# Completion semaphores and waits for the indirect scatter of token rows into the expert regions

A Trainium2 kernel in raw Bass, reviewed for correctness before it was run.

## The reference

~~~python
import numpy as np
import jax
import jax.numpy as jnp
def _softmax(x, axis=-1):
    return jax.nn.softmax(x, axis=axis)
def _gelu(x):
    return jax.nn.gelu(x, approximate=True)
def _silu(x):
    return jax.nn.silu(x)
def _sigmoid(x):
    return jax.nn.sigmoid(x)
def _layernorm(x, axis=-1, eps=1e-05):
    m = jnp.mean(x, axis=axis, keepdims=True)
    v = jnp.var(x, axis=axis, keepdims=True)
    return (x - m) / jnp.sqrt(v + eps)
def _scatter_add(tgt, idx, src, axis=0):
    return tgt.at[idx].add(src)
def _segment_sum(src, seg, n):
    return jax.ops.segment_sum(src, seg, n)
kernel_name = 'mk_metaformer_d1_conv_nchw256_r4_fcadaa'
def setup_inputs(seed: int=0):
    np.random.seed(seed)
    _w = jnp.asarray
    def _rec_inputs():
        import jax
        import jax.numpy as jnp
        _gk = jax.random.key(seed)
        x = -0.0003929 + 0.9999 * jax.random.normal(jax.random.fold_in(_gk, 1), (64, 64, 16, 16), jnp.float32)
        return x
    x = _rec_inputs()
    def _L0_conv_setup():
        import jax, jax.numpy as jnp
        import numpy as np
        A_BIT = 4
        W_BIT = 4
        EPS = 1e-05
        def _ste_round(x, n):
            return x + jax.lax.stop_gradient(jnp.round(x * n) / n - x)
        def quant_act(x):
            n = float(2 ** A_BIT - 1)
            return _ste_round(jnp.clip(x, 0.0, 1.0), n)
        def quant_weight(w):
            n = float(2 ** W_BIT - 1)
            t = jnp.tanh(w)
            t = t / (2.0 * jnp.max(jnp.abs(t))) + 0.5
            return 2.0 * _ste_round(t, n) - 1.0
        def batchnorm(x, gamma, beta):
            mean = jnp.mean(x, axis=(0, 2, 3), keepdims=True)
            var = jnp.var(x, axis=(0, 2, 3), keepdims=True)
            xn = (x - mean) * jax.lax.rsqrt(var + EPS)
            return xn * gamma[None, :, None, None] + beta[None, :, None, None]
        def conv3x3(x, w):
            return jax.lax.conv_general_dilated(x, w, window_strides=(1, 1), padding=((1, 1), (1, 1)), dimension_numbers=('NCHW', 'OIHW', 'NCHW'))
        key = jax.random.key(seed)
        kx, kw1, kw2 = jax.random.split(key, 3)
        N, C, H, W = (64, 64, 16, 16)
        fan = C * 9
        inp = {'x': jax.random.normal(kx, (N, C, H, W), dtype=jnp.float32), 'gamma1': jnp.ones((C,), jnp.float32), 'beta1': jnp.zeros((C,), jnp.float32), 'w1': jax.random.normal(kw1, (C, C, 3, 3), jnp.float32) / np.sqrt(fan), 'gamma2': jnp.ones((C,), jnp.float32), 'beta2': jnp.zeros((C,), jnp.float32), 'w2': jax.random.normal(kw2, (C, C, 3, 3), jnp.float32) / np.sqrt(fan), 'pat': jnp.array([[0, 1, 0], [1, 1, 1], [0, 1, 0]], dtype=jnp.int32)}
        return inp
    _L0_conv_all = _L0_conv_setup()
    _L0_conv_in = {k: v for k, v in _L0_conv_all.items() if k in ('gamma1', 'beta1', 'w1', 'gamma2', 'beta2', 'w2', 'pat')}
    del _L0_conv_all
    def _L0_ffn_setup():
        import jax, jax.numpy as jnp
        import numpy as np
        N_EXPERTS = 8
        TOP_K = 2
        key = jax.random.key(seed)
        ks = jax.random.split(key, 5)
        B, T, C, E, H = (8, 512, 64, 8, 682)
        scale = 1.0 / np.sqrt(C)
        return {'x': jax.random.normal(ks[0], (B, T, C), dtype=jnp.float32), 'router_w': jax.random.normal(ks[1], (E, C), dtype=jnp.float32) * scale, 'w1': jax.random.normal(ks[2], (E, H, C), dtype=jnp.float32) * scale, 'w2': jax.random.normal(ks[3], (E, C, H), dtype=jnp.float32) * (1.0 / np.sqrt(H)), 'w3': jax.random.normal(ks[4], (E, H, C), dtype=jnp.float32) * scale}
    _L0_ffn_all = _L0_ffn_setup()
    _L0_ffn_in = {k: v for k, v in _L0_ffn_all.items() if k in ('router_w', 'w1', 'w2', 'w3')}
    del _L0_ffn_all
    return {'x': x, 'L0_conv_gamma1': _L0_conv_in['gamma1'], 'L0_conv_beta1': _L0_conv_in['beta1'], 'L0_conv_w1': _L0_conv_in['w1'], 'L0_conv_gamma2': _L0_conv_in['gamma2'], 'L0_conv_beta2': _L0_conv_in['beta2'], 'L0_conv_w2': _L0_conv_in['w2'], 'L0_conv_pat': _L0_conv_in['pat'], 'L0_ffn_router_w': _L0_ffn_in['router_w'], 'L0_ffn_w1': _L0_ffn_in['w1'], 'L0_ffn_w2': _L0_ffn_in['w2'], 'L0_ffn_w3': _L0_ffn_in['w3']}
def reference(x, L0_conv_gamma1, L0_conv_beta1, L0_conv_w1, L0_conv_gamma2, L0_conv_beta2, L0_conv_w2, L0_conv_pat, L0_ffn_router_w, L0_ffn_w1, L0_ffn_w2, L0_ffn_w3):
    import jax
    import jax.numpy as jnp
    def _L0_conv_ref(x, gamma1, beta1, w1, gamma2, beta2, w2, pat):
        import jax, jax.numpy as jnp
        import numpy as np
        A_BIT = 4
        W_BIT = 4
        EPS = 1e-05
        def _ste_round(x, n):
            return x + jax.lax.stop_gradient(jnp.round(x * n) / n - x)
        def quant_act(x):
            n = float(2 ** A_BIT - 1)
            return _ste_round(jnp.clip(x, 0.0, 1.0), n)
        def quant_weight(w):
            n = float(2 ** W_BIT - 1)
            t = jnp.tanh(w)
            t = t / (2.0 * jnp.max(jnp.abs(t))) + 0.5
            return 2.0 * _ste_round(t, n) - 1.0
        def batchnorm(x, gamma, beta):
            mean = jnp.mean(x, axis=(0, 2, 3), keepdims=True)
            var = jnp.var(x, axis=(0, 2, 3), keepdims=True)
            xn = (x - mean) * jax.lax.rsqrt(var + EPS)
            return xn * gamma[None, :, None, None] + beta[None, :, None, None]
        def conv3x3(x, w):
            return jax.lax.conv_general_dilated(x, w, window_strides=(1, 1), padding=((1, 1), (1, 1)), dimension_numbers=('NCHW', 'OIHW', 'NCHW'))
        m = pat.astype(jnp.float32)
        out = conv3x3(quant_act(batchnorm(x, gamma1, beta1)), quant_weight(w1) * m)
        out = conv3x3(quant_act(batchnorm(out, gamma2, beta2)), quant_weight(w2) * m)
        return out + x
    def _L0_ffn_ref(x, router_w, w1, w2, w3):
        import jax, jax.numpy as jnp
        import numpy as np
        N_EXPERTS = 8
        TOP_K = 2
        B, T, C = x.shape
        flat = x.reshape(-1, C)
        logits = flat @ router_w.T
        probs = jax.nn.softmax(logits, axis=-1)
        topk_probs, topk_idx = jax.lax.top_k(probs, TOP_K)
        topk_probs = topk_probs / (jnp.sum(topk_probs, axis=-1, keepdims=True) + 1e-09)
        onehot = jax.nn.one_hot(topk_idx, N_EXPERTS, dtype=flat.dtype)
        gates = jnp.einsum('nk,nke->ne', topk_probs, onehot)
        h1 = jnp.einsum('nc,ehc->neh', flat, w1)
        h3 = jnp.einsum('nc,ehc->neh', flat, w3)
        h = jax.nn.silu(h1) * h3
        y = jnp.einsum('neh,ech->nec', h, w2)
        out = jnp.einsum('ne,nec->nc', gates, y)
        return out.reshape(B, T, C)
    def _gn(v, G=32, eps=1e-05):
        B_, C_, H_, W_ = v.shape
        g = v.reshape(B_, G, C_ // G, H_, W_)
        m = jnp.mean(g, axis=(2, 3, 4), keepdims=True)
        s = jnp.var(g, axis=(2, 3, 4), keepdims=True)
        return ((g - m) / jnp.sqrt(s + eps)).reshape(v.shape)
    def _ln_c(v, eps=1e-06):
        m = jnp.mean(v, axis=1, keepdims=True)
        s = jnp.var(v, axis=1, keepdims=True)
        return (v - m) / jnp.sqrt(s + eps)
    def _ln_t(v, eps=1e-05):
        m = jnp.mean(v, axis=-1, keepdims=True)
        s = jnp.var(v, axis=-1, keepdims=True)
        return (v - m) / jnp.sqrt(s + eps)
    def _to_tokens(v):
        B_, C_, H_, W_ = v.shape
        return v.reshape(B_, C_, H_ * W_).transpose(0, 2, 1)
    def _from_tokens(t, like):
        B_, C_, H_, W_ = like.shape
        return t.transpose(0, 2, 1).reshape(B_, C_, H_, W_)
    x = x + _L0_conv_ref(_ln_c(x), L0_conv_gamma1, L0_conv_beta1, L0_conv_w1, L0_conv_gamma2, L0_conv_beta2, L0_conv_w2, L0_conv_pat)
    t = _to_tokens(x)
    t = t + _L0_ffn_ref(_ln_t(t), L0_ffn_router_w, L0_ffn_w1, L0_ffn_w2, L0_ffn_w3)
    x = _from_tokens(t, x)
    return x
_drawn_inputs = setup_inputs
def setup_inputs(seed=0):
    import zlib
    import numpy as np
    out = dict(_drawn_inputs(seed))
    spreads = {'L0_conv_gamma1': (1.0, 0.2),
     'L0_conv_beta1': (0.0, 0.1),
     'L0_conv_gamma2': (1.0, 0.2),
     'L0_conv_beta2': (0.0, 0.1)}
    factors = {}
    for name, (base, spread) in spreads.items():
        noise = np.random.default_rng([zlib.crc32(name.encode()), seed]).standard_normal(out[name].shape)
        drawn = base * np.exp(spread * noise) if base else spread * noise
        out[name] = jnp.asarray(drawn.astype(out[name].dtype))
    for name, factor in factors.items():
        out[name] = (out[name] * factor).astype(out[name].dtype)
    return out
~~~

## The kernel before

This version passed the check below.

Parts that the change does not touch are left out, as marked.

~~~python
from contextlib import ExitStack
import concourse.bass as bass
from concourse import mybir
ALU = mybir.AluOpType
ACT = mybir.ActivationFunctionType
AX = mybir.AxisListType
F32 = mybir.dt.float32
F32R = mybir.dt.float32r
BF16 = mybir.dt.bfloat16
I32 = mybir.dt.int32
ROUND = 1.5 * 2.0 ** 23
LEVELS = 15.0
NOT_CHOSEN = -1e30
def conv_moe_kernel(nc, x, gamma1, beta1, w1, gamma2, beta2, w2, pat, router_w, ew1, ew2, ew3, out):
    N, C, H, W = x.shape
    E, HID, _ = ew1.shape
    HW = H * W
    HALF = N // 2
    S = 512
    IMG = S // HW
    NS = HALF * HW // S
    G = S // 128
    GH = 2 * G
    NP = NS // 2
    GP = 2 * GH
    TOK = N * HW
    TAPS = 9
    ROW = C + 2
    T = 512
    TH = T // 2
    REG = TOK + T
    DUMMY = E * REG
    SNAPS = tuple(range(4, NS + 1))
    FULL = [(2 * TOK * n // NS - E * (T - 1)) // T // 4 * 4 for n in SNAPS]
    ROWS_AHEAD, ROWS_PER_TILE = 100, 3.8
    RING = 8
    NF = FULL[-1]
    NH = ((2 * TOK - NF * T) // TH + E - 1 + 1) // 2 * 2
    NT = NF + NH // 2
    HT = HID // 128
    HR = HID - HT * 128
    KT = HT + 1
    WST = (2 * HT + 1) * 128
    LV = len(SNAPS)
# ... lines 45 to 48 left out
    xs = nc.dram_tensor("expert_rows", [E * REG + TH, ROW], F32).ap()
    yout = nc.dram_tensor("result_rows", [2 * TOK, C], F32).ap()
    wsc = nc.dram_tensor("expert_w13", [E * 128, WST], F32).ap()
    w2sc = nc.dram_tensor("expert_w2", [E * 128, KT * C], F32).ap()
    with ExitStack() as ctx:
        def sb(name, shape, dt=F32):
            return ctx.enter_context(nc.sbuf_tensor(name, shape, dt))
        def sem(name):
            return ctx.enter_context(nc.semaphore(name))
        bank = [ctx.enter_context(nc.psum_tensor(f"bank{i}", [128, 512], F32)) for i in range(8)]
# ... lines 59 to 74 left out
        xb = sb("x_all", [128, NS * S])
        yb = sb("y_and_rows", [128, NS * GH * ROW])
        rows_all = yb[:, :].rearrange("p (s g r) -> p s g r", s=NS, g=GH)
        cb = sb("conv1_all", [128, NS * S])
        gb = sb("gamma_beta", [128, 4])
# ... lines 80 to 99 left out
        slot_f = sb("slot_f", [128, 2, GP])
        slot_all = sb("slot_all", [128, NS, 2 * GH], I32)
        token = sb("token_no", [128, GP])
        rw = sb("router_rows", [E, C])
        rwm = sb("router_mean", [E, 1])
        rwc = sb("router_centred", [E, 2, C])
        rwt = sb("router_T", [128, 2 * E])
        lg = sb("logits", [128, NS, GH, E])
        top2 = sb("second_minus_first", [128, NS, GH])
        ra = sb("route_a", [128, GP, E])
        rb = sb("route_b", [128, GP, E])
# ... lines 111 to 118 left out
        counts = bases[:, SNAPS[0] - 1:NS, :]
        gate = sb("gates", [128, 2, NS, GH])
        gsum = sb("gate_sum", [128, NS, GH])
        tm = sb("tile_map_work", [128, 8, LV, E])
        run = sb("tile_map_sums", [128, 2, 2 * LV * E])
# ... lines 124 to 205 left out
        rs_rdy = sem("row_squares_ready")
        rsd_rdy = sem("row_sd_ready")
        ch_rdy = sem("chosen_ready")
        pos_rdy = sem("positions_ready")
        slot_rdy = sem("slots_ready")
        scat = [sem(f"row_scatter{u}") for u in range(2)]
        rr_rdy = sem("router_rows_centred")
        rT2 = sem("router_turned")
        rwt_rdy = sem("router_T_ready")
        w_in = sem("w13_in")
        w2_in = sem("w2_in")
        w_zero = sem("w_zeroed")
        ws_rdy = sem("w_split_ready")
        wt_ps = sem("w_turned")
        wt_sb = sem("w_stacked")
        w_out = sem("w_out")
        ex_rdy = sem("exp_ready")
        ex_go = sem("exp_go")
        dummy_out = sem("dummy_out")
        map_rdy = sem("map_cols_ready")
        mapT_rdy = sem("map_turned")
        tmap_rdy = sem("tile_map_ready")
        ends_rdy = sem("region_ends_ready")
        pad_out = sem("pad_out")
        xr_in = [[sem(f"{n}_rows_in{u}") for u in range(2)] for n in ("tile", "second")]
        wt_in = [[sem(f"{n}_w_in{u}") for u in range(2)] for n in ("tile", "second")]
        split_rdy = sem("split_ready")
        xt_rdy = sem("xT_ready")
        xt_sb = sem("xT_copied")
        h1_rdy = sem("h1_ready")
        h3_rdy = sem("h3_ready")
        silu_rdy = sem("silu_ready")
        mul_rdy = sem("hidden_ready")
        w2_rdy = sem("w2_done")
        y_sb = sem("y_copied")
        ro_rdy = sem("rows_out_ready")
        yr_sb = sem("y_rows_ready")
        y_out = [sem(f"y_scatter{v}") for v in range(4)]
        yk_in = [sem(f"results_in{p}") for p in range(NP)]
        gate_rdy = sem("gates_ready")
        g0_rdy = sem("gated_first_ready")
        g2_rdy = sem("gated_second_ready")
        g1_rdy = sem("gated_sum_ready")
        fin_rdy = sem("sum_turned")
        o_rdy = sem("out_ready")
        o_out = sem("out_stored")
        passed = sem("passed")
        def wait_apart(eng, sem_, value):
            eng.wait_ge(sem_, value)
            eng.sem_inc(passed, 1)
        def stripe(t, s):
            return t[:, bass.ds(s * S, S)]
        def pipelined(eng, front, back, n):
            front(0, 0)
            front(1, 1)
            back(0, 0)
            front(2, 0)
            back(1, 1)
            with eng.Fori(1, n // 2 - 1) as turn:
                i = 2 * turn
                front(i + 1, 1)
                back(i, 0)
                front(i + 2, 0)
                back(i + 1, 1)
            front(n - 1, 1)
            back(n - 2, 0)
            back(n - 1, 1)
        def pairs(eng, step):
            step(0, first=True)
            with eng.Fori(1, NP - 2) as p:
                step(p)
            step(NP - 2, last=2)
            step(NP - 1, last=1)
        def tiles(eng, tile):
            for v in range(4):
                tile(v, v, (0, 0, 0), first=v == 0)
            with eng.Fori(1, NF // 4 - 1) as four:
                for v in range(4):
                    tile(4 * four + v, v, (0, 0, 0))
            tile(NF - 4, 0, (0, 0, 0))
            tile(NF - 3, 1, (0, 0, 0))
            tile(NF - 2, 2, (0, 0, 1))
            tile(NF - 1, 3, (0, 1, 1))
            with eng.Fori(NF // 4, NT // 4 - 1) as four:
                for v in range(4):
                    tile(4 * four + v, v, (1, 1, 1))
            tile(NT - 4, 0, (1, 1, 1))
            tile(NT - 3, 1, (1, 1, 1))
            tile(NT - 2, 2, (1, 1, 1), last=2)
            tile(NT - 1, 3, (1, 1, 1), last=1)
        conv_ps = [bank[0], bank[1]]
        w_bf = [bank[6 + k][:, 128:512].bitcast(BF16)[:, 0:TAPS * C] for k in range(2)]
        h1_ps, h3_ps, y_ps = bank[0:3], bank[3:6], bank[6]
        turn_ps = bank[7]
        def w_bank(b):
            return bank[6 + b % 2]
        cen_ps, bc_ps, var_ps = [bank[0:2], bank[2:4]], bank[4:6], bank[6:8]
        wmt_ps, wma_ps = bank[5][0:2, 0:C], bank[5][0:C, C:C + 2]
        sqs = [sq[:, :, :], cb[:, 0:2 * S].rearrange("p (u n) -> p u n", u=2)]
        rT_ps, lg_ps, pos_ps = bank[2:4], bank[4][:, 0:GP * E], bank[5][:, 0:(GP + 1) * E]
        fin_ps = [bank[0:2], bank[2:4]]
        def gate_of(k, p):
            return gate[:, k, 2 * p:2 * p + 2, :].rearrange("p a g -> p (a g)").unsqueeze(2).broadcast_to([128, GP, C])
        NSMALL = 2 + 1 + 1
        block = ctx.enter_context(nc.Block())
        @block.sync
        def _(sp):
            for p in range(NP):
                if p >= 2:
                    sp.wait_ge(x_in[p % 2], 32 * (p // 2))
                for h in range(2):
                    sp.dma_start(xb[64 * h:64 * h + 64, 2 * S * p:2 * S * (p + 1)]
                                 .rearrange("c (i p) -> c i p", i=2 * IMG), xv[h, p]).then_inc(x_in[p % 2], 16)
                if p == 1:
                    for k, w in enumerate((w1, w2)):
                        sp.dma_start(wc[:, k, :], w.rearrange("o i a b -> o (i a b)")).then_inc(small_in, 16)
                    sp.dma_start(pati[:], pat.rearrange("a b -> (a b)").partition_broadcast(C)).then_inc(small_in, 16)
                    sp.dma_start(rw[:], router_w).then_inc(small_in, 16)
            for k, v in enumerate((gamma1, beta1, gamma2, beta2)):
                for h in range(2):
                    sp.dma_start(gb[64 * h:64 * h + 64, k:k + 1],
                                 v.rearrange("(c a) -> c a", a=1)).then_inc(gb_in, 16)
            sp.wait_ge(const_v, 1)
            sp.dma_start(xs[DUMMY:DUMMY + TH, :].rearrange("(p g) c -> p g c", g=2),
                         pad_rows[:]).then_inc(dummy_out, 16)
            sp.wait_ge(w_zero, 1)
            def weights_in(e):
                for k, w in enumerate((ew1, ew3)):
                    we = w.rearrange("e h c -> e (h c)")
                    sp.dma_start(wr[:, k, :, :].rearrange("p t c -> p (t c)"),
                                 we[bass.ds(e, 1), 0:HT * 128 * C].rearrange("a (p n) -> (a p) n", p=128)
                                 ).then_inc(w_in, 16)
                    sp.dma_start(wt[TAIL3 * k:TAIL3 * k + HR, :],
                                 we[bass.ds(e, 1), HT * 128 * C:HID * C].rearrange("a (p n) -> (a p) n", p=HR)
                                 ).then_inc(w_in, 16)
            def weights2_in(e):
                sp.dma_start(wr2[:], ew2[bass.ds(e, 1), :, :].rearrange("a c h -> (a c) h")).then_inc(w2_in, 16)
            def weights_out(e):
                sp.dma_start(wsc[bass.ds(e * 128, 128), :], wstk[:].bitcast(F32)).then_inc(w_out, 16)
                sp.dma_start(w2sc[bass.ds(e * 128, 128), :], w2s[:].rearrange("p k c -> p (k c)")).then_inc(w_out, 16)
            weights_in(0)
            weights2_in(0)
            with sp.Fori(0, E - 1) as e:
                sp.wait_ge(ws_rdy, 2 * e + 2)
                weights_in(e + 1)
                sp.wait_ge(wt_sb, 4 * e + 4)
                weights2_in(e + 1)
                weights_out(e)
            sp.wait_ge(wt_sb, 4 * E)
            weights_out(E - 1)
            sp.wait_ge(dummy_out, 16)
            sp.wait_ge(tmap_rdy, 1)
            sp.wait_ge(w_out, 32 * E)
            def scattered(stripes):
                for u in range(2):
                    sp.wait_ge(scat[u], 16 * 2 * GH * ((stripes + 1 - u) // 2))
            def load_rows(j, u, two=0):
                sp.wait_ge(split_rdy, j + 1)
                n = T >> two
                for i in range(1 + two):
                    at = tmap[0:1, two, bass.ds(2 * j - 2 * NF + i if two else j, 1)]
                    src = sp.value_load(at, min_val=0, max_val=DUMMY if two else DUMMY - T)
                    sp.dma_start(xrow[u][:, 2 * i:2 * i + n // 128, :],
                                 xs[bass.ds(src, n), :].rearrange("(p g) c -> p g c", g=n // 128)
                                 ).then_inc(xr_in[i][u], 16)
            def load_weights(j, u, two=0, first=False):
                for i in range(1 + two):
                    at = tmap[0:1, 2 + two, bass.ds(2 * j - 2 * NF + i if two else j, 1)]
                    exp = sp.value_load(at, min_val=0, max_val=(E - 1) * 128)
                    if not first and i == 0:
                        sp.wait_ge(h1_rdy, KT * j - KT)
                    sp.dma_start(wbuf[i][u].bitcast(F32), wsc[bass.ds(exp, 128), :]).then_inc(wt_in[i][u], 16)
                    if not first and i == 0:
                        sp.wait_ge(w2_rdy, KT // 2 * j - KT // 2 + 2)
                    sp.dma_start(w2buf[i][u].rearrange("p k c -> p (k c)"), w2sc[bass.ds(exp, 128), :]
                                 ).then_inc(wt_in[i][u], 16)
            def pad(e):
                end = sp.value_load(ends[0:1, e:e + 1], min_val=0, max_val=DUMMY - TH)
                sp.dma_start(xs[bass.ds(end, TH), :].rearrange("(p g) c -> p g c", g=2), pad_rows[:]).then_inc(pad_out, 16)
            scattered(SNAPS[0])
            for u in range(2):
                load_rows(u, u)
                load_weights(u, u, first=True)
            for j in range(2, NF):
                if j in FULL:
                    scattered(SNAPS[FULL.index(j) + 1])
                load_rows(j, j % 2)
                load_weights(j, j % 2)
                if j == 2:
                    sp.wait_ge(ends_rdy, 1)
                if j - 2 < E:
                    pad(j - 2)
            sp.wait_ge(tmap_rdy, 2)
            sp.wait_ge(pad_out, 16 * E)
            with sp.Fori(NF // 2, NT // 2) as pair_:
                j = 2 * pair_
                for u in range(2):
                    load_rows(j + u, u, two=1)
                    load_weights(j + u, u, two=1)
            for v in range(4):
                sp.wait_ge(y_out[v], 64 * (NT // 4))
            for p in range(NP):
                for k in range(2):
                    sp.dma_start(yk[k][p].rearrange("q (i n) -> q i n", i=2),
                                 yout[p * 4 * S + k * TOK:(p + 1) * 4 * S + k * TOK, :]
                                 .rearrange("(i q g) c -> q i (g c)", i=2, g=GH)).then_inc(yk_in[p], 16)
            for p in range(NP):
                sp.wait_ge(o_rdy, 2 * p + 6)
                for h in range(2):
                    sp.dma_start(outv[h, p], xb[64 * h:64 * h + 64, 2 * S * p:2 * S * (p + 1)]
                                 .rearrange("c (i p) -> c i p", i=2 * IMG)).then_inc(o_out, 16)
            sp.wait_ge(o_out, 32 * NP)
        @block.gpsimd
        def _(pool):
            def made(ins, n=[0]):
                n[0] += 1
                ins.then_inc(p_step, 1)
                pool.wait_ge(p_step, n[0])
            made(nc.gpsimd.memset(ident[:], 0.0))
            made(nc.gpsimd.affine_select(out=ident[:], in_=ident[:], compare_op=ALU.not_equal, fill=1.0,
                                         base=0, pattern=[[-1, 128]], channel_multiplier=1))
            made(nc.gpsimd.tensor_copy(ident_bf[:], ident[:]))
            made(nc.gpsimd.memset(before[:], 1.0))
            made(nc.gpsimd.affine_select(out=before[:], in_=before[:], compare_op=ALU.is_gt, fill=0.0,
                                         base=0, pattern=[[1, 128]], channel_multiplier=-1))
            iota = lambda t, pattern, base, cm: made(nc.gpsimd.iota(t, pattern=pattern, base=base,
                   channel_multiplier=cm, allow_small_or_imprecise_dtypes=True))
            iota(first_pref[:], [[0, GP], [-1, E]], E, 0)
            iota(expert_no[:], [[0, LV], [1, E]], 0, 0)
            iota(region[:], [[0, LV], [1, E]], 0, 0)
            iota(tile_no[:], [[0, 1]], 0, 1)
            iota(token0[:], [[2 * S, 2], [1, GH]], 0, GH)
            made(nc.gpsimd.memset(ones_bf[:], 1.0))
            pool.sem_inc(const_p, 1)
            for t in (chosen, rwt, wblk, *qpad):
                ins = nc.gpsimd.memset(t[:], 0.0)
            ins.then_inc(zero_p, 1)
            pool.wait_ge(small_in, 16 * NSMALL)
            made(nc.gpsimd.tensor_copy(patf[:], pati[:]))
            def residual(s):
                pool.wait_ge(y_rdy, s + 2)
                nc.gpsimd.dma_start(stripe(xb, s), stripe(yb, s), accum_op=ALU.add).then_inc(x_res, 16)
            for s in range(4):
                residual(s)
            pool.wait_ge(wq_rdy, 4)
            wv = wc[:].rearrange("o k (i t) -> o (k i) t", t=TAPS)
            nc.gpsimd.tensor_tensor(wv, wv, patf[:].unsqueeze(1).broadcast_to([C, 2 * C, TAPS]),
                                    ALU.mult).then_inc(wmask_rdy, 1)
            for s in range(4, NS):
                residual(s)
            def scatter_row(i):
                s, k, g = i // (2 * GH), i % (2 * GH) // GH, i % GH
                u = s % 2
                if i % (2 * GH) == 0:
                    wait_apart(pool, slot_rdy, s + 1)
                    if s >= 2:
                        wait_apart(pool, scat[u], (s - u) * 128)
                nc.gpsimd.indirect_dma_start(
                    xs, bass.IndirectOffsetOnAxis(ap=slot_all[:, s, k * GH + g:k * GH + g + 1], axis=0),
                    rows_all[:, s, g, :], None).then_inc(scat[u], 16)
            def scatter_y(j, v):
                wait_apart(pool, yr_sb, j + 3)
                if j >= 4:
                    wait_apart(pool, y_out[v], 64 * (j // 4))
                for g in range(4):
                    nc.gpsimd.indirect_dma_start(
                        yout, bass.IndirectOffsetOnAxis(ap=dest_all[:, j, g:g + 1], axis=0),
                        yrow[j % RING][:, g, :], None, bounds_check=2 * TOK - 1, oob_is_err=False
                    ).then_inc(y_out[v], 16)
            done = 0
            for j in range(NT):
                upto = min(int(ROWS_AHEAD + ROWS_PER_TILE * j), 2 * GH * NS)
                while done < upto:
                    scatter_row(done)
                    done += 1
                scatter_y(j, j % 4)
            assert done == 2 * GH * NS
            pool.wait_ge(gate_rdy, 1)
            for p in range(NP):
                pool.wait_ge(yk_in[p], 32)
                y = yk[1][p].rearrange("p (g c) -> p g c", g=GP)
                nc.gpsimd.tensor_tensor(y, y, gate_of(1, p), ALU.mult).then_inc(g2_rdy, 1)
        @block.scalar
        def _(act):
            act.sem_inc(c1_rdy, 2)
            act.sem_inc(x1_kept, 2)
            act.sem_inc(y_sb, 1)
            act.wait_ge(small_in, 16 * NSMALL)
            nc.scalar.activation(wc[:], wc[:], ACT.Tanh).then_inc(th_rdy, 1)
            def square(p):
                v = p % 2
                for u in range(2):
                    s = 2 * p + u
                    act.wait_ge(cen_rdy, s + 1)
                    if u == 0:
                        act.wait_ge(var_rdy, p)
                    nc.scalar.activation(sqs[v][:, u, :], cen_ps[v][u][:], ACT.Square).then_inc(sq_rdy, 1)
                    nc.scalar.activation(stripe(yb, s), cen_ps[v][u][:], ACT.Copy).then_inc(y_cen, 1)
            def sd(p):
                act.wait_ge(sd_rdy, 2 * p + 1)
                nc.scalar.activation(st[:, 1, :], st[:, 0, :], ACT.Sqrt).then_inc(sd_rdy, 1)
            def levels(n):
                if n == 0:
                    act.wait_ge(wrec_rdy, 1)
                    for k in range(2):
                        ins = nc.scalar.activation(wc[:, k, :], wc[:, k, :], ACT.Copy, bias=0.5, scale=wrec[:, k:k + 1])
                elif n == 1:
                    act.wait_ge(wq_rdy, 1)
                    ins = nc.scalar.activation(wc[:], wc[:], ACT.Copy, bias=ROUND, scale=LEVELS)
                elif n == 2:
                    act.wait_ge(wq_rdy, 2)
                    ins = nc.scalar.activation(wc[:], wc[:], ACT.Copy, bias=-ROUND)
                elif n == 3:
                    act.wait_ge(wq_rdy, 3)
                    ins = nc.scalar.activation(wc[:], wc[:], ACT.Copy, bias=-LEVELS, scale=2.0)
                else:
                    k = n - 4
                    act.wait_ge(wmask_rdy, 1)
                    for d in range(2):
                        ins = nc.scalar.activation(wdup[:, k, :, d, :],
                                                   wc[:, k, :].rearrange("o (i t) -> o t i", t=TAPS), ACT.Copy)
                ins.then_inc(wq_rdy, 1)
            def blocks(k):
                act.wait_ge(wT_rdy, k + 1)
                turned = w_bf[k].rearrange("p (t c) -> p t c", t=TAPS)
                nc.scalar.activation(wblk[0:64, k, :, 0:64], turned[0:64], ACT.Copy)
                nc.scalar.activation(wblk[64:128, k, :, 64:128], turned[64:128], ACT.Copy).then_inc(wb_rdy, 1)
            square(0)
            square(1)
            for p in range(NP):
                sd(p)
                if p + 2 < NP:
                    square(p + 2)
                if p < 6:
                    levels(p)
            act.wait_ge(zero_p, 1)
            blocks(0)
            blocks(1)
            def affine(l, s, u):
                act.wait_ge(qp_rdy, s + l * NS + 1)
                nc.scalar.activation(qt[u][:], stripe(cb if l else yb, s), ACT.Relu,
                                     bias=aff[:, l, 1:2], scale=aff[:, l, 0:1]).then_inc(q_rdy, 1)
            def keep_conv1(s, u):
                act.wait_ge(cv_rdy, s + 3)
                nc.scalar.activation(stripe(cb, s), conv_ps[u][:], ACT.Copy).then_inc(c1_rdy, 1)
            act.wait_ge(bva_rdy, 1)
            nc.scalar.activation(bt[:, 0, 1:2], bt[:, 0, 0:1], ACT.Sqrt).then_inc(bsd_rdy, 1)
            act.wait_ge(aff_rdy, 1)
            pipelined(act, lambda s, u: affine(0, s, u), keep_conv1, NS)
            act.wait_ge(bva_rdy, 2)
            nc.scalar.activation(bt[:, 1, 1:2], bt[:, 1, 0:1], ACT.Sqrt).then_inc(bsd_rdy, 1)
            act.wait_ge(aff_rdy, 2)
            def squares(p):
                for u in range(2):
                    s = 2 * p + u
                    act.wait_ge(x1_rdy, s + 3)
                    nc.scalar.activation(stripe(xb, s), x1[u][:], ACT.Copy).then_inc(x1_kept, 1)
                for u in range(2):
                    act.wait_ge(rT_rdy, 2 * p + u + 1)
                    nc.scalar.activation(sq[:, u, :], rT_ps[u][:], ACT.Square).then_inc(rs_rdy, 1)
            def route(p, first=False, last=0):
                act.wait_ge(rsd_rdy, 2 * p + 1)
                nc.scalar.activation(st[:, 1, :], st[:, 0, :], ACT.Sqrt).then_inc(rsd_rdy, 1)
                if not last:
                    for u in range(2):
                        affine(1, 2 * p + 4 + u, u)
                if not first:
                    wait_apart(act, w_out, 32 * p)
                for b in range(3):
                    n = min(512, WST - 512 * b)
                    act.wait_ge(wt_ps, 4 * p + b + 1)
                    nc.scalar.activation(wstk[:, 512 * b:512 * b + n], w_bank(b)[:, 0:n],
                                         ACT.Copy).then_inc(wt_sb, 1)
                act.wait_ge(wt_ps, 4 * p + 4)
                nc.scalar.activation(w2s[:, 0:HT, :].rearrange("p k c -> p (k c)"), w_bank(3)[:, 0:HT * C],
                                     ACT.Copy)
                nc.scalar.activation(w2s[0:HR, HT, :], w_bank(3)[0:HR, HT * C:KT * C],
                                     ACT.Copy).then_inc(wt_sb, 1)
                if last != 1:
                    squares(p + 1)
            for s in range(4):
                affine(1, s, s % 2)
            squares(0)
            pairs(act, route)
            act.wait_ge(ex_go, 1)
            nc.scalar.activation(lg[:], lg[:], ACT.Exp).then_inc(ex_rdy, 1)
            nc.scalar.activation(top2[:], top2[:], ACT.Exp).then_inc(ex_rdy, 1)
            nc.scalar.activation(silu_first[:], half_col[:, 0:1], ACT.Silu)
            def silu(j, k):
                m = 128 if k < HT else HR
                act.wait_ge(h1_rdy, KT * j + k + 1)
                nc.scalar.activation(sbuf[k % 3][0:m, :], h1_ps[k % 3][0:m, :], ACT.Silu).then_inc(silu_rdy, 1)
            def copy_xT(j, u):
                act.wait_ge(xt_rdy, j + 1)
                nc.scalar.activation(xT[0][u][:], turn_ps[:], ACT.Copy)
                nc.scalar.activation(xT[1][u][0:C, :], turn_ps[C:2 * C, :], ACT.Copy)
                nc.scalar.activation(xT[1][u][C:2 * C, :], turn_ps[0:C, :], ACT.Copy).then_inc(xt_sb, 1)
            def copy_y(j, u):
                act.wait_ge(w2_rdy, KT // 2 * j + KT // 2 + 2)
                act.wait_ge(ro_rdy, j + 1)
                nc.scalar.activation(ysb[u], y_ps[:], ACT.Copy).then_inc(y_sb, 1)
            def tile(j, v, two, first=False, last=0):
                u = v % 2
                if not first:
                    copy_y(j - 1, 1 - u)
                for k in range(KT):
                    silu(j, k)
                if last != 1:
                    copy_xT(j + 1, 1 - u)
            copy_xT(0, 0)
            tiles(act, tile)
            copy_y(NT - 1, 1)
            act.wait_ge(gate_rdy, 1)
            for p in range(NP):
                act.wait_ge(yk_in[p], 32)
                y = yk[0][p].rearrange("p (g c) -> p g c", g=GP)
                for g in range(GP):
                    ins = nc.scalar.activation(y[:, g, :], y[:, g, :], ACT.Copy,
                                               scale=gate[:, 0, 2 * p + g // GH, g % GH:g % GH + 1])
                ins.then_inc(g0_rdy, 1)
        @block.vector
        def _(dve):
# ... lines 628 to 644 left out
            V = nc.vector
# ... lines 646 to 666 left out
            for h in range(2):
                one(V.tensor_scalar(pair[:, C * h:C * h + C], fold[:], 0.5, None, ALU.mult))
            one(V.tensor_scalar(region[:], region[:], float(REG), None, ALU.mult))
            one(V.tensor_copy(base[:], region[:, 0, :]))
            V.tensor_copy(token[:], token0[:]).then_inc(const_v, 1)
            dve.wait_ge(th_rdy, 1)
            V.tensor_reduce(wmax[:], wc[:], AX.X, ALU.max, apply_absolute_value=True).then_inc(wm_rdy, 1)
            one(V.tensor_reduce(rwm[:], rw[:], AX.X, ALU.add))
            one(V.tensor_scalar(rwm[:], rwm[:], -1.0 / C, None, ALU.mult))
            V.tensor_scalar(rwc[:, 0, :], rw[:], rwm[:, 0:1], None, ALU.add)
            V.tensor_scalar(rwc[:, 1, :], rw[:], rwm[:, 0:1], None, ALU.add).then_inc(rr_rdy, 1)
            dve.wait_ge(wmt_rdy, 1)
            one(V.tensor_reduce(wmax_row[:], wmt_ps, AX.X, ALU.max))
# ... lines 680 to 689 left out
            def variance(p):
                dve.wait_ge(var_rdy, p + 2)
                V.tensor_scalar(st[:, 0, :], var_ps[p % 2][:, 0:GP], 1e-6, None, ALU.add).then_inc(sd_rdy, 1)
            def spread(p):
                c = ln.begin(p, 5)
# ... lines 695 to 710 left out
            dve.wait_ge(wma_rdy, 1)
            one(V.tensor_scalar(wrec[:], wma_ps, 2.0, None, ALU.mult))
            V.reciprocal(wrec[:], wrec[:]).then_inc(wrec_rdy, 1)
            spread(0)
# ... lines 715 to 756 left out
            def quant_pad(l, s, u):
                dve.wait_ge(q_chain.sem, s + l * NS + 1)
                dve.wait_ge(cv_rdy, s + l * NS + 1)
                V.tensor_scalar(qpad[u][:, :, 1:H + 1, 1:W + 1],
                                qt[u][:].rearrange("p (i a b) -> p i a b", i=IMG, a=H), -ROUND, None,
                                ALU.add).then_inc(qp_rdy, 1)
            def quantise(l, s, u):
# ... lines 764 to 773 left out
            pipelined(dve, lambda s, u: quantise(0, s, u),
                      lambda s, u: None if isinstance(s, int) and s == 0 else stats1(s - 1, 1 - u), NS)
            stats1(NS - 1, 1)
            batch_norm(1, 1.0 / (LEVELS * LEVELS))
# ... lines 778 to 789 left out
            def route(p, first=False, last=0):
                c = r_chain.begin(p, 21)
                wideof = lambda a, n: a.unsqueeze(2).broadcast_to([128, a.shape[1], n])
                wr_ = wr[:].rearrange("p k t c -> p (k t) c")
                rows_p = of_pair(rows_all, p)
                lgs, m2 = of_pair(lg, p), of_pair(top2, p)
                def high():
# ... lines 797 to 808 left out
                def norm_rows(u):
                    def work():
                        rows_s = rows_all[:, bass.ds(2 * p + u, 1)].rearrange("p a g r -> p (a g) r")
                        ins = V.tensor_tensor(rows_s[:, :, 0:C], rT_ps[u][:].rearrange("p (g c) -> p g c", c=C),
                                              wideof(st[:, 2, GH * u:GH * u + GH], C), ALU.mult)
                        if u == 1:
                            ins.then_inc(rn_rdy, 1)
                    return work
                next_conv = [lambda u=u: add_conv(p + 1, u) if last != 1 else None for u in range(2)]
                quant = [lambda f=f, u=u: f(1, 2 * p + 4 + u, u) if not last else None
                         for f in (quant_round, quant_pad) for u in range(2)]
                assert 2 * HT <= 12
# ... lines 821 to 838 left out
                c(V.tensor_tensor(rb[:], ra[:], wideof(m2, E), ALU.is_equal),
                  lambda: V.tensor_scalar(token[:], token[:], float(4 * S), None, ALU.add))
                c(V.tensor_tensor(rb[:], rb[:], first_pref[:], ALU.mult))
                c(V.tensor_reduce(mm[:], rb[:], AX.X, ALU.max))
# ... lines 843 to 849 left out
                c(V.tensor_tensor(rk[:], oh[:], pos[:, 0:GP, :].unsqueeze(1).broadcast_to([128, 2, GP, E]), ALU.mult),
                  lambda: V.tensor_copy(base[:], pos[:, GP, :]),
                  lambda: V.tensor_copy(bases[:, bass.ds(2 * p, 2)], pos[:, GH:GP + 1:GH, :]))
                c(V.tensor_reduce(slot_f[:], rk[:], AX.X, ALU.add))
                V.tensor_copy(slot_all[:, bass.ds(2 * p, 2)].rearrange("p i (k g) -> p k i g", k=2),
# ... lines 855 to 874 left out
            Z = LV * E
# ... lines 876 to 885 left out
            def place(a_, in_t, less_, n_of, start, rows_, reg, exps, col):
                one(V.tensor_scalar(a_, less_, tile_no[:, 0:1], None, ALU.add))
                one(V.tensor_tensor(in_t, a_, n_of, ALU.is_lt))
                one(V.scalar_tensor_tensor(in_t, a_, 0.0, in_t, ALU.is_ge, ALU.mult))
# ... lines 890 to 896 left out
                one(V.tensor_reduce(tcol[:, 2 + col:3 + col], in_t, AX.X, ALU.add))
            one(V.tensor_scalar(begin, begin, float(T), None, ALU.mult))
            place(flat(a), flat(in_), flat(tmp), flat(tiles_of), flat(begin), T, flat(region[:]),
                  flat(expert_no[:]), 0)
# ... lines 901 to 903 left out
            V.tensor_copy(tmap[:, 0, :], bank[5][0:1, 0:128])
            V.tensor_scalar(tmap[:, 2, :], bank[5][0:1, 128:256], 128.0, None, ALU.mult).then_inc(tmap_rdy, 1)
            rest, first, nh, ah, inh, less = (th[:, k] for k in range(6))
            one(V.tensor_scalar(a, tmp, float(NF), 0.0, ALU.add, ALU.max))
            one(V.tensor_tensor(a, a, tiles_of, ALU.min))
            one(V.tensor_reduce(first, a.rearrange("p l e -> p e l"), AX.X, ALU.add))
            one(V.tensor_scalar(first, first, float(T), None, ALU.mult))
            one(V.tensor_tensor(rest, cnt[:, LV - 1, :], first, ALU.subtract))
            one(V.tensor_scalar(nh, rest, TH / 2 - 0.5, 1.0 / TH, ALU.add, ALU.mult))
# ... lines 913 to 920 left out
            V.tensor_copy(tmap[:, 1, :], bank[5][0:1, 256:384])
            V.tensor_scalar(tmap[:, 3, :], bank[5][0:1, 384:512], 128.0, None, ALU.mult).then_inc(tmap_rdy, 1)
            d_chain = chain("vector_split")
            def split(j, u, two=0):
# ... lines 925 to 1001 left out
        def _(pe):
# ... lines 1003 to 1072 left out
            pair_up(0)
            pipelined(pe, lambda s, u: conv(0, s, u), lambda s, u: None, NS)
            pair_up(1)
            pe.wait_ge(rwt_rdy, 1)
# ... lines 1077 to 1199 left out
_INS = ['x', 'L0_conv_gamma1', 'L0_conv_beta1', 'L0_conv_w1', 'L0_conv_gamma2', 'L0_conv_beta2', 'L0_conv_w2',
        'L0_conv_pat', 'L0_ffn_router_w', 'L0_ffn_w1', 'L0_ffn_w2', 'L0_ffn_w3']
def kernel(**inputs):
# ... lines 1203 to 1208 left out
    for name in _INS:
        a = np.ascontiguousarray(inputs[name])
        arrays[f"in_{name}"] = a
        args.append(nc.dram_tensor(f"in_{name}", a.shape, mb.dt.from_np(a.dtype), kind="ExternalInput").ap())
    shape = inputs['x'].shape
    args.append(nc.dram_tensor("out_0", shape, mb.dt.from_np(np.dtype("float32")), kind="ExternalOutput").ap())
# ... lines 1215 to 1218 left out
~~~

## The change

The kernel scatters 256 groups of normalised token rows into per-expert DRAM regions, using two completion semaphores. The change alternates those semaphores on every scatter instead of on every stripe. Each scatter first waits until the previous scatter on its own semaphore has landed, so each semaphore has at most one DMA in flight. The sync engine's wait for "the first n stripes are in place" is restated to match the new split.

~~~diff
--- before.py
+++ after.py
@@ -357,9 +357,9 @@
             sp.wait_ge(tmap_rdy, 1)
             sp.wait_ge(w_out, 32 * E)
             def scattered(stripes):
                 for u in range(2):
-                    sp.wait_ge(scat[u], 16 * 2 * GH * ((stripes + 1 - u) // 2))
+                    sp.wait_ge(scat[u], 16 * GH * stripes)
             def load_rows(j, u, two=0):
                 sp.wait_ge(split_rdy, j + 1)
                 n = T >> two
                 for i in range(1 + two):
@@ -454,16 +454,15 @@
             for s in range(4, NS):
                 residual(s)
             def scatter_row(i):
                 s, k, g = i // (2 * GH), i % (2 * GH) // GH, i % GH
-                u = s % 2
                 if i % (2 * GH) == 0:
                     wait_apart(pool, slot_rdy, s + 1)
-                    if s >= 2:
-                        wait_apart(pool, scat[u], (s - u) * 128)
+                if i >= 2:
+                    wait_apart(pool, scat[i % 2], 16 * (i // 2))
                 nc.gpsimd.indirect_dma_start(
                     xs, bass.IndirectOffsetOnAxis(ap=slot_all[:, s, k * GH + g:k * GH + g + 1], axis=0),
-                    rows_all[:, s, g, :], None).then_inc(scat[u], 16)
+                    rows_all[:, s, g, :], None).then_inc(scat[i % 2], 16)
             def scatter_y(j, v):
                 wait_apart(pool, yr_sb, j + 3)
                 if j >= 4:
                     wait_apart(pool, y_out[v], 64 * (j // 4))
~~~

## The check

The check is the build for the chip, then a run in the instruction-level simulator with its race detector on. The run must end, and the outputs must be finite and agree with the reference within bounds. The ways it can end:

A. it passes
B. a data race: two accesses to the same memory (SBUF, PSUM or DRAM) that nothing orders, a PSUM bank conflict among them
C. a semaphore race: a wait that different increments can meet, or an increment or clear that is not ordered with a wait and can change what the wait sees
D. deadlock or hang: instructions wait on each other for ever, whether the build finds the cycle, the simulator stops, or the run times out
E. NaN or inf turns up in an output or on the way
F. wrong values: finite, but they differ from the reference by more than the check allows
G. a read of memory that was never written or still holds another tile's data, or an access out of bounds
H. the build refuses the kernel: no space, an operand or instruction that the hardware rules do not allow, or a check of the builder such as low-precision accumulation
I. the chip stops the program with an error

## The review, before the run

Sizes: `NS` = 16, `GH` = 8, `NP` = 8, so there are 16 scatters per stripe and 256 in all. `NF` = 56, `NH` = 24, `NT` = 68, and `FULL` = 8, 12, ..., 56.

**Pool counts.** Scatter i increments `scat[i % 2]` by 16 after `wait_apart(pool, scat[i % 2], 16 * (i // 2))`. Before scatter i, exactly i // 2 scatters have used that semaphore.
- i = 2 waits for 16, which is scatter 0. i = 3 waits for 16 on the other semaphore, which is scatter 1. i = 255 waits for 127 · 16 = 2032.
- Each wait therefore asks for everything issued so far on its semaphore, and no later increment can stand in for it.
- The Trainium skill's "DMA: Bandwidth & Descriptors" warns that two DMAs in flight on one semaphore can satisfy a wait early. Here only one is in flight per semaphore.

**SP counts.** `scattered` now waits for `16 * GH * stripes` on both semaphores.
- A stripe has 16 scatters, an even number starting at an even i, so each stripe gives 8 to each parity, or 128 per semaphore.
- For 4 stripes that is 512 each. For 5 stripes it is 640 each, or 40 + 40 = 80 scatters, exactly five stripes.
- For 16 stripes it is 2048, the final total, so the last wait is reachable. Odd stripe counts need no special case.
- Value 640 cannot be reached by a later scatter while an earlier one is missing, because scatters of one parity form a chain. Pool may increment further while SP waits, which is harmless for a ge wait and was already so before.

**Old ordering kept.** The old code waited at stripe s for stripe s-2. The new chain implies that and more. `wait_apart(pool, slot_rdy, s + 1)` still guards the first scatter of every stripe and covers the rest by Pool program order, so `slot_all` and `rows_all` are written before they are read.

**xs in DRAM.**
- SP reads of full tiles still follow `scattered(SNAPS[0])` and `scattered(SNAPS[FULL.index(j) + 1])`, with the same set of stripes complete. j = 52 waits for all 16.
- The half tiles come after that. `pad` still waits for `ends_rdy`, and its destinations do not change.
- Scatters to distinct slots could already overlap. Now at most two do.

**Reuse of yb.** Each stripe has its own 528 columns in `rows_all`, so no row buffer is overwritten between stripes. The later `yk` loads come after SP's wait for 2048 on both semaphores.

**Deadlock.**
- The new wait depends only on an already issued DMA whose inputs are ready, so it adds no cross-engine edge.
- The interleaving with `scatter_y` is unchanged. 100 scatters go out before `scatter_y(0)`, and all 256 are out by turn 42, since 100 + 3.8 · 42 = 259.6. Tile 52 is the first to need all of them.
- An intermediate case: tile 32 needs 11 stripes, 176 scatters, which are issued by turn 20.

**Builder.**
- `u` is removed and no longer used in `scatter_row`. All indices are Python integers.
- `wait_apart` puts each wait on its own increment of `passed`, so the DMA collects no extra waits.
- `passed` rises from 169 to 409 over Pool and ScalarE. No shown line waits on it, and 409 is below the 2048 that `scat` already reached.

**Numerics.** Data, slots and destinations are untouched. The cost is time: the old scheme let up to 32 scatters be outstanding, the new one two. A slower Pool delays tiles but breaks no ordering.

**Least trust.** The `scattered` formula deserves the least trust, together with any unseen consumer of `scat` that still counts by stripe parity. The shown consumers are SP and Pool, both converted. A consumer waiting for the full total would see the same 2048.

Chances: A 93%, B 2%, C 2%, D 1%, E 0%, F 1%, G 0.5%, H 0.5%, I 0%.

Forecast: A.

## The result

The version passed the check. It also gave the right result on a Trainium2 chip.

## An earlier try

An earlier version of this change failed with a semaphore race:

~~~text
SemaphoreRace: Pool (I-2639) waits for semaphore $148 row_scatter0 >= 16, which can be met by Pool (I-2634) (incremented it to 16) and also by Pool (I-2637) (incremented it to 32): on hardware the wait may pass after either.
~~~

From that version to this one:

~~~diff
--- before.py
+++ after.py
@@ -28,19 +28,18 @@
     ROW = C + 2
     T = 512
     TH = T // 2
     REG = TOK + T
     DUMMY = E * REG
     SNAPS = tuple(range(4, NS + 1))
     FULL = [(2 * TOK * n // NS - E * (T - 1)) // T // 4 * 4 for n in SNAPS]
     ROWS_AHEAD, ROWS_PER_TILE = 100, 3.8
     RING = 8
-    IN_FLIGHT = 2
     NF = FULL[-1]
     NH = ((2 * TOK - NF * T) // TH + E - 1 + 1) // 2 * 2
     NT = NF + NH // 2
     HT = HID // 128
     HR = HID - HT * 128
     KT = HT + 1
     WST = (2 * HT + 1) * 128
     LV = len(SNAPS)
     TAIL3 = 64
@@ -353,19 +352,19 @@
                 weights2_in(e + 1)
                 weights_out(e)
             sp.wait_ge(wt_sb, 4 * E)
             weights_out(E - 1)
             sp.wait_ge(dummy_out, 16)
             sp.wait_ge(tmap_rdy, 1)
             sp.wait_ge(w_out, 32 * E)
             def scattered(stripes):
                 for u in range(2):
-                    sp.wait_ge(scat[u], 16 * 2 * GH * ((stripes + 1 - u) // 2))
+                    sp.wait_ge(scat[u], 16 * GH * stripes)
             def load_rows(j, u, two=0):
                 sp.wait_ge(split_rdy, j + 1)
                 n = T >> two
                 for i in range(1 + two):
                     at = tmap[0:1, two, bass.ds(2 * j - 2 * NF + i if two else j, 1)]
                     src = sp.value_load(at, min_val=0, max_val=DUMMY if two else DUMMY - T)
                     sp.dma_start(xrow[u][:, 2 * i:2 * i + n // 128, :],
                                  xs[bass.ds(src, n), :].rearrange("(p g) c -> p g c", g=n // 128)
                                  ).then_inc(xr_in[i][u], 16)
@@ -450,28 +449,25 @@
                 residual(s)
             pool.wait_ge(wq_rdy, 4)
             wv = wc[:].rearrange("o k (i t) -> o (k i) t", t=TAPS)
             nc.gpsimd.tensor_tensor(wv, wv, patf[:].unsqueeze(1).broadcast_to([C, 2 * C, TAPS]),
                                     ALU.mult).then_inc(wmask_rdy, 1)
             for s in range(4, NS):
                 residual(s)
             def scatter_row(i):
                 s, k, g = i // (2 * GH), i % (2 * GH) // GH, i % GH
-                u = s % 2
                 if i % (2 * GH) == 0:
                     wait_apart(pool, slot_rdy, s + 1)
-                    if s >= 2:
-                        wait_apart(pool, scat[u], (s - u) * 128)
-                elif i % (2 * GH) >= IN_FLIGHT:
-                    wait_apart(pool, scat[u], (s - u) * 128 + 16 * (i % (2 * GH) - IN_FLIGHT + 1))
+                if i >= 2:
+                    wait_apart(pool, scat[i % 2], 16 * (i // 2))
                 nc.gpsimd.indirect_dma_start(
                     xs, bass.IndirectOffsetOnAxis(ap=slot_all[:, s, k * GH + g:k * GH + g + 1], axis=0),
-                    rows_all[:, s, g, :], None).then_inc(scat[u], 16)
+                    rows_all[:, s, g, :], None).then_inc(scat[i % 2], 16)
             def scatter_y(j, v):
                 wait_apart(pool, yr_sb, j + 3)
                 if j >= 4:
                     wait_apart(pool, y_out[v], 64 * (j // 4))
                 for g in range(4):
                     nc.gpsimd.indirect_dma_start(
                         yout, bass.IndirectOffsetOnAxis(ap=dest_all[:, j, g:g + 1], axis=0),
                         yrow[j % RING][:, g, :], None, bounds_check=2 * TOK - 1, oob_is_err=False
                     ).then_inc(y_out[v], 16)
~~~

## Which parts matter

Each of these was run through the same check:

- the change without its part at lines 361 to 361 (from `sp.wait_ge(scat[u], 16 * 2 * GH * ((stripes + 1 - u) // 2))`) of the kernel before: passed the check
- the change without its part at lines 458 to 465 (from `u = s % 2`) of the kernel before: failed with a semaphore race ("SemaphoreRace: SP (I-517) waits for semaphore $148 row_scatter0 >= 640, which can be met by Pool (I-2840) (incremented it to 528), Pool (I-2843) (incremented it to 544), Pool (I-2846) (incremented it to 560), Pool (I-2849) (incremented it to 576), Pool (I-2852) (incremented it to 592), Pool (I-2855) (incremented it to 608), Pool (I-2858) (incremented it to 624), Pool (I-2861) (incremented it to 640) and also by Pool (I-2840) (incremented it to 528), Pool (I-2843) (incremented it to 544), Pool (I-2846) (incremented it to 560), Pool (I-2849) (incremented i")

## Why

It holds because every wait on `scat` in the shown code asks for a number that only one set of landed scatters can produce.

**Pool's own waits.** Scatter i increments `scat[i % 2]` after `wait_apart(pool, scat[i % 2], 16 * (i // 2))`. Exactly i // 2 scatters were issued earlier on that semaphore, so the wait asks for all of them. At i = 2 that is 16, from scatter 0 alone, because scatter 1 counts on the other semaphore. At i = 255 it is 127 · 16 = 2032. At most one scatter is in flight per semaphore, so no later increment can stand in for a missing one.

The earlier try decides this point. It kept `u = s % 2`, let scatters 0 and 1 of stripe 0 go out on `scat[0]`, and then waited before scatter 2 for `(s - u) * 128 + 16 * (i % (2 * GH) - IN_FLIGHT + 1)` = 16. Either scatter could supply that 16, and the tool said so: "which can be met by Pool (I-2634) (incremented it to 16) and also by Pool (I-2637) (incremented it to 32)". Alternating the semaphore keeps two scatters in flight without this ambiguity.

**The version before.** It also had up to 16 scatters of a stripe outstanding on one semaphore, yet it passed. Its waits asked only for totals of whole stripes, with nothing issued beyond the total that Pool itself was waiting for. SP's waits likewise fell on multiples of 256, and Pool did not start the next stripe on a semaphore before the previous one there had landed.

**SP's wait.** `16 * GH * stripes` is 128 per stripe on each semaphore. A stripe is 16 scatters starting at an even i, so eight go to each parity. Five stripes give 640 on both, and 16 stripes give 2048, the final total.

The run without the Pool part shows that this number belongs to the alternation. With stripe parity, stripes 0 and 2 bring `scat[0]` to 512, and 640 falls in the middle of stripe 4, with eight of its sixteen scatters counted. Nothing orders those sixteen among themselves, and the tool refused the wait for "row_scatter0 >= 640", listing increments from 528 to 640.

**The old SP formula with the new Pool code passed.** For even counts both formulas give the same value. For five stripes the old one asks for 768 on `scat[0]` and 512 on `scat[1]`. The 768 needs scatter 94. Before it, Pool issued scatter 93, which had waited for `scat[1]` to reach 736, so odd scatters up to 91 had landed. Five stripes end at scatter 79, so the old formula waits too long but is safe. The new formula makes the wait exact; correctness did not require it.

**Deadlock.** Each new wait looks back to a DMA already issued. Asking for `16 * (i // 2 + 1)` would have made Pool wait for the scatter behind its own wait (not run).

**Not settled.** No run shows the time gained or lost, with two scatters outstanding instead of up to 32. That two scatters in flight go to different rows of `xs` rests on slot code partly left out; the pass supports it.

## On a chip

The version also gave the right result on a Trainium2 chip, so what stays open includes other timings and other inputs than those met in that run. The Trainium skill's "DMA: Bandwidth & Descriptors" says that the up to sixteen engines of a DMA finish independently and that two DMAs in flight on one semaphore can fill a count early; by the code's counts, no semaphore of the new scatter has two in flight.

## The review in hindsight

The forecast was right. The deciding step was: "Each wait therefore asks for everything issued so far on its semaphore, and no later increment can stand in for it." That is exactly what the earlier try lacked. The check of `scattered` at an odd count, 640 on both semaphores for five stripes, was also the right place to test, since the run with only that part kept failed at 640.

One weakness is real. The review put least trust in the `scattered` formula without asking what the unconverted formula would have done. Carrying 768 and 512 through the new chain would have shown an over-wait that is safe, as the run with the old line confirmed. The earlier try failed on one of Pool's own waits. The forecast was not affected.

## What to carry to other kernels

When a change limits how many DMAs are in flight, check every wait that asks for part of what has been issued on its semaphore: if a second DMA counting on that semaphore is outstanding, and it was issued without a wait for the first, either one can meet the wait. Check that each in-flight slot has its own semaphore, or that the wait asks for the full total issued on the semaphore and nothing more is issued on it before that total has landed. When increments move to other semaphores, recount each consumer at odd and intermediate counts, and ask whether a mismatch waits too long or passes early; the runs here show the first passing and the second refused as a race.
